# A change to a kernel

A Trainium2 kernel in raw Bass. Each change is traced through the code before it is run; then its result is given, and at the end why.

## The inputs

The reference program's inputs, by name, type and shape:

~~~text
L0_attn_x: float32 [4, 512, 128]
L0_attn_qkv_w: float32 [384, 128]
L0_attn_proj_w: float32 [128, 128]
L0_attn_proj_b: float32 [128]
L0_attn_slopes: float32 [16]
L0_ffn_w1_w: float32 [512, 128]
L0_ffn_w1_s: float32 [512]
L0_ffn_w2_w: float32 [512, 128]
L0_ffn_w2_s: float32 [512]
L0_ffn_h1_w: float32 [512, 512]
L0_ffn_h1_s: float32 [512]
L0_ffn_h2_w: float32 [512, 512]
L0_ffn_h2_s: float32 [512]
L0_ffn_w3_w: float32 [128, 512]
L0_ffn_w3_s: float32 [128]
L1_attn_ln_w: float32 [128]
L1_attn_ln_b: float32 [128]
L1_attn_proj_W: float32 [128, 128]
L1_attn_proj_b: float32 [128]
L1_attn_fconv_W: float32 [128, 128]
L1_attn_fconv_b: float32 [128]
L1_attn_bconv_W: float32 [128, 128]
L1_attn_bconv_b: float32 [128]
L1_attn_deltaBC_W: float32 [96, 128]
L1_attn_dt_W: float32 [128, 64]
L1_attn_dt_b: float32 [128]
L1_attn_A_log: float32 [128, 16]
L1_attn_D: float32 [128]
L1_ffn_w_router: float32 [8, 128]
L1_ffn_w_gate: float32 [256, 128]
L1_ffn_w_down: float32 [8, 128, 256]
L2_attn_Mq: float32 [128, 512]
L2_attn_Mk: float32 [128, 512]
L2_attn_Mv: float32 [128, 128]
L2_ffn_r1_w: float32 [64, 134]
L2_ffn_r1_b: float32 [64]
L2_ffn_r2_w: float32 [32, 64]
L2_ffn_w_up: float32 [32, 512, 128]
L2_ffn_w_down: float32 [32, 128, 256]
L2_ffn_a_up: float32 [16, 256, 128]
L2_ffn_a_down: float32 [16, 128, 128]
L3_attn_w_q: float32 [128, 128]
L3_attn_w_k: float32 [128, 128]
L3_attn_w_v: float32 [128, 128]
L3_attn_w_o: float32 [128, 128]
L3_ffn_gate_weight: float32 [8, 128]
L3_ffn_W1: float32 [8, 128, 512]
L3_ffn_b1: float32 [8, 512]
L3_ffn_W2: float32 [8, 512, 128]
L3_ffn_b2: float32 [8, 128]
L3_ffn_Ws1: float32 [128, 512]
L3_ffn_bs1: float32 [512]
L3_ffn_Ws2: float32 [512, 128]
L3_ffn_bs2: float32 [128]
~~~

## The kernel

This version passes the check below. Parts that the changes do not touch are left out, as marked.

~~~python
import concourse.bass as bass
from concourse import mybir
from contextlib import ExitStack
import numpy as np
F32 = mybir.dt.float32
BF16 = mybir.dt.bfloat16
I32 = mybir.dt.int32
U32 = mybir.dt.uint32
ALU = mybir.AluOpType
ACT = mybir.ActivationFunctionType
AX = mybir.AxisListType
B = 4
N = 512
# ... lines 14 to 22 left out
class Core:
# ... lines 24 to 32 left out
    def flag(self, name):
        ctx = self.ctx if self.stage_ctx is None else self.stage_ctx
        handle = ctx.enter_context(self.nc.semaphore(name))
        if self.stage_ctx is not None:
            self.stage_flags.append(handle)
# ... lines 38 to 53 left out
def wait(engine, semaphore, value):
    if value > 0:
        engine.wait_ge(semaphore, value)
def keep_busy(core, pe, out, times):
    rows, size = out.shape
    for _ in range(times):
        core.nc.tensor.matmul(out, core.nothing[:, 0:rows], core.ones_row[:, 0:size], start=True, stop=True)
def layernorm_stage(core, xT, tag, out=None, prefetch=None, wide_range=False, busy=True):
# ... lines 62 to 66 left out
    with ExitStack() as mem:
# ... lines 68 to 81 left out
        def _(pe):
# ... lines 83 to 92 left out
            if busy:
                pe.wait_ge(logvar_ready, done + 1)
                keep_busy(core, pe, var[:, 0:N], 2)
# ... lines 96 to 134 left out
QT = N // P
# ... lines 136 to 140 left out
GROUP = 4
GROUPS = HEADS // GROUP
ALL_GROUPS = B * GROUPS
HEAD_PAIRS = HEADS // 2
VPAD = 32
# ... lines 146 to 152 left out
GROUP_STEPS = GROUP // 2 * QT
BATCH_STEPS = GROUP_STEPS * GROUPS
ATT_STEPS = BATCH_STEPS * B
U = 2 * GROUP_STEPS
RING_BANKS = 3
PRODUCTS_AT = (5, 7, 13, 15)
VALUES_AT = 29
TURN_AT = (9, 17, 25, 1)
LAST_TURN_AT = 0
NORM_AT = (27, 3, 11, 19)
HEADS_AT = 21
OUT_AT = 23
# ... lines 165 to 185 left out
def attend(core, A, xT, tag, M, alibi, loads):
    nc = core.nc
    LAG, SUM_LAG, PROB_RING = (13, 2, 4) if alibi else (14, 3, 6)
# ... lines 189 to 204 left out
    v_ps_ready = flag("v_ps")
    v_kept = flag("v_kept")
    scores_ready = flag("scores")
    least_ready = flag("least")
    least_turned_ps = flag("least_turned_ps")
    turned_kept = flag("turned_kept")
    split_step = flag("split_step")
    least_split = flag("least_split")
    least_placed = [flag(f"least_placed{n}") for n in range(2)]
    turned_ready = flag("turned_scores")
    probs_ready = flag("probs")
    sums_ready = flag("sums")
    values_kept = flag("values_kept")
    values_turned = flag("values_turned")
    inverse_ready = flag("inverse")
    normalised = flag("normalised")
    heads_turned = flag("heads_turned")
    headsT_kept = flag("headsT_kept")
    out_ready = flag("out_ready")
    added = flag("added")
    if alibi:
        slopes_loaded = flag("slopes_loaded")
        tables_loaded = flag("tables_loaded")
        slope_step = flag("slope_step")
        q_cleared = flag("q_cleared")
        k_cleared = flag("k_cleared")
        factors_ready = flag("factors")
        alibi_ready = flag("alibi")
        diag_ready = flag("diag")
        bias_ready = flag("bias_ready")
    else:
        minus_set = flag("minus_set")
        minus_placed = flag("minus_placed")
    def between(i):
        steps = [t for t in TURN_AT[:3] + NORM_AT[:1] if i < B]
        if i > 0:
            steps += (TURN_AT[3] if i < B else LAST_TURN_AT,) + NORM_AT[1:] + (HEADS_AT, OUT_AT)
        if i + 1 < B:
            steps += PRODUCTS_AT + (VALUES_AT,)
        return steps
# ... lines 245 to 254 stand in the diff
            return ALL_GROUPS - 1
        if s in TURN_AT:
            return GROUPS * i + (TURN_AT.index(s) if s != TURN_AT[-1] else -1)
        return GROUPS * i + (0 if s == NORM_AT[0] else NORM_AT.index(s) - GROUPS)
    def turns(s):
        return s in TURN_AT or s == LAST_TURN_AT
    with ExitStack() as mem:
        if alibi:
            stack = core.sb(mem, f"{tag}_stack", [LEAST_AT + LOWER_ROWS, 2, HEADS, N], BF16)
        else:
            stack = core.sb(mem, f"{tag}_stack", [P, 2, HEAD_PAIRS, N], BF16)
            minus = core.sb(mem, f"{tag}_minus", [LEAST_ROWS, N], BF16)
        vpad = core.sb(mem, f"{tag}_vpad", [P, 2, KT, HEADS, VWIDE])
        prod = core.sb(mem, f"{tag}_prod", [C, 2, 2, N])
        parts = core.sb(mem, f"{tag}_p", [C, 2, 3, N], BF16)
        least = core.sb(mem, f"{tag}_least_sb", [P, 2, U])
        least_turned = core.sb(mem, f"{tag}_least_turned", [U, 2, P])
        least_rest = core.sb(mem, f"{tag}_least_rest", [U, P])
        least_parts = core.sb(mem, f"{tag}_least_parts", [U, 2, LEAST_ROWS, P], BF16)
        probs = core.sb(mem, f"{tag}_probs_sb", [P, PROB_RING, 2, N])
        values = core.sb(mem, f"{tag}_values_sb", [P, 2, N])
        inverse = core.sb(mem, f"{tag}_inv", [P, 2, QT * GROUP])
        heads = core.sb(mem, f"{tag}_o", [P, QT, C])
        headsT = core.sb(mem, f"{tag}_oT", [C, N])
        if alibi:
            window = core.sb(mem, f"{tag}_window", [P, WINDOW])
            slopes = core.sb(mem, f"{tag}_slopes", [P, HEADS])
            slope_parts = core.sb(mem, f"{tag}_slope_parts", [P, 3, HEADS])
            slope_part = core.sb(mem, f"{tag}_slope_part", [P, 3, HEADS], BF16)
            slope_rest = core.sb(mem, f"{tag}_slope_rest", [P, HEADS])
            which = core.sb(mem, f"{tag}_which", [P, 2, 4])
            pattern = core.sb(mem, f"{tag}_pattern", [P, 2, N])
            factor = core.sb(mem, f"{tag}_factor", [P, 2, HEADS])
            steps_table = core.sb(mem, f"{tag}_steps", [P, P], BF16)
            slopes_diag = core.sb(mem, f"{tag}_slopes_diag", [P, 3, HEADS, P], BF16)
            bias = core.sb(mem, f"{tag}_bias", [P, HEADS, WINDOW])
            biased = core.sb(mem, f"{tag}_biased", [P, 2, N])
            spacer = core.sb(mem, f"{tag}_spacer", [1, U])
        s_ps = core.ps(mem, f"{tag}_s_ps", [P, 4, N])
        t_ps = core.ps(mem, f"{tag}_t_ps", [P, RING_BANKS, N])
        o_ps = core.ps(mem, f"{tag}_o_ps", [P, N])
        block = mem.enter_context(core.block())
        def wait(engine, semaphore, value):
            if value > 0:
                engine.wait_ge(semaphore, value)
        def bank(*use):
            return t_ps[:, use_of[use] % RING_BANKS, :]
        def unit(e, u):
            return (2 * (u // QT) + e) * QT + u % QT if alibi else e * GROUP_STEPS + u
# ... lines 304 to 309 left out
        def products_bank(i, n):
            return s_ps[:, n, :] if i == 0 else bank("between", i - 1, PRODUCTS_AT[n])
        @block.sync
        def _(sp):
# ... lines 314 to 319 left out
            def load(k):
                i, g = divmod(k, GROUPS)
# ... lines 322 to 399 left out
        def _(pe):
            def free_bank(*use):
# ... lines 402 to 404 left out
                kind, i, s = uses[n]
                if kind == "turned":
                    wait(pe, probs_ready, 2 * i + s + 1)
                elif turns(s):
                    wait(pe, turned_kept, group_at(i, s) + 1)
                elif s in NORM_AT:
                    wait(pe, normalised, group_at(i, s) + 1)
                elif s in PRODUCTS_AT:
                    wait(pe, products, 4 * (i + 1) + PRODUCTS_AT.index(s) + 1)
                elif s == VALUES_AT:
                    wait(pe, v_kept, i + 2)
                elif s == HEADS_AT:
                    wait(pe, headsT_kept, i)
                elif s == OUT_AT:
                    wait(pe, added, i)
            def project_values(i):
                free_bank("between", i - 1, VALUES_AT)
                for t in range(KT):
                    at = (i * KT + t) * P
                    last = nc.tensor.matmul(bank("between", i - 1, VALUES_AT)[:, t * C:(t + 1) * C], xT[:, at:at + P],
                                            wqkv[:, 4, :], start=True, stop=True)
                last.then_inc(v_ps_ready, 1)
            def score(x, e):
                k, u = divmod(x, GROUP_STEPS)
                pair, t = divmod(u, QT)
                if e == 0:
                    if u == 0:
                        wait(pe, loaded[k % GROUPS], 16 * (2 if alibi else 4) * (k // GROUPS + 1))
                    if x == 0:
                        wait(pe, products, 4)
                if alibi:
                    wait(pe, least_ready, 2 * x + e - 3)
                elif e == 0:
                    wait(pe, least_ready, x - 1)
                made = nc.tensor.matmul(s_ps[:, 2 * (x % 2) + e, :],
                                        operand(0, k, pair, e, SCORE_ROWS)[:, t * P:(t + 1) * P],
                                        operand(1, k, pair, e, SCORE_ROWS), start=True, stop=True)
                if alibi or e == 1:
                    made.then_inc(scores_ready, 1)
            def turned(y, e):
                k, u = divmod(y, GROUP_STEPS)
                t, pair = divmod(u, 2)
                h = GROUP * (k % GROUPS) + 2 * pair + e
                out = bank("turned", y, e)
                if y == 0 and e == 0 and not alibi:
                    wait(pe, minus_placed, 32)
                if u == 0 and e == 0:
                    wait(pe, least_placed[k % 2], 16 * LEAST_ROWS * (k // 2 + 1))
                    if alibi and k < GROUPS:
                        wait(pe, diag_ready, k + 1)
                        wait(pe, tables_loaded, 48)
                free_bank("turned", y, e)
                last = nc.tensor.matmul(out, operand(1, k, pair, e, TURNED_ROWS)[:, t * P:(t + 1) * P],
                                        operand(0, k, pair, e, TURNED_ROWS), start=True, stop=not alibi)
                if alibi:
                    for r in range(3):
                        last = nc.tensor.matmul(out[:, t * P:(t + 1) * P], slopes_diag[:, r, h, :],
                                                steps_table[:, :], start=False, stop=(r == 2))
                last.then_inc(turned_ready, 1)
            def sum_values(z):
                k, t = divmod(z, KT)
                i, g = divmod(k, GROUPS)
                wait(pe, probs_ready, 4 * z + 4)
                if t == 0:
                    wait(pe, values_kept, k)
                    if g == 0:
                        wait(pe, v_kept, i + 1)
                for h in range(GROUP):
                    y = 2 * z + h // 2
                    last = nc.tensor.matmul(o_ps[h * VPAD:h * VPAD + VWIDE, :], vpad[:, i % 2, t, g * GROUP + h, :],
                                            probs[:, y % PROB_RING, h % 2, :], start=(t == 0), stop=(t == KT - 1))
                last.then_inc(sums_ready, 1)
            def make_between(i, s):
                if s == VALUES_AT:
                    project_values(i + 1)
                    return
                out = bank("between", i, s)
                free_bank("between", i, s)
                if turns(s):
                    k = group_at(i, s)
                    wait(pe, least_ready, (U if alibi else GROUP_STEPS) * (k + 1))
                    nc.tensor.transpose(out[0:U, 0:P], least[:, k % 2, :], core.ident[:, :]) \
                        .then_inc(least_turned_ps, 1)
                if s in PRODUCTS_AT:
                    if alibi:
                        wait(pe, core.more_x_loaded, 16)
                    nc.tensor.matmul(out, wqkv[:, PRODUCTS_AT.index(s), :], xT[:, cols(i + 1)],
                                     start=True, stop=True).then_inc(products_ps, 1)
                if s in NORM_AT:
                    k = group_at(i, s)
                    wait(pe, values_kept, k + 1)
                    for t in range(QT):
                        last = nc.tensor.transpose(out[:, t * P:(t + 1) * P], values[:, k % 2, t * P:(t + 1) * P],
                                                   core.ident[:, :])
                    last.then_inc(values_turned, 1)
                if s == HEADS_AT:
                    wait(pe, normalised, GROUPS * i)
                    for t in range(QT):
                        last = nc.tensor.transpose(out[:, t * P:(t + 1) * P], heads[:, t, :], core.ident[:, :])
                    last.then_inc(heads_turned, 1)
                if s == OUT_AT:
                    wait(pe, headsT_kept, i)
                    wait(pe, out_w_loaded, 32)
                    nc.tensor.matmul(out, wproj[:, :], headsT[:, :], start=True, stop=True).then_inc(out_ready, 1)
            wait(pe, w_loaded, 16)
            if alibi:
                wait(pe, core.x_loaded, 16)
            for n in range(4):
                nc.tensor.matmul(products_bank(0, n), wqkv[:, n, :], xT[:, cols(0)],
                                 start=True, stop=True).then_inc(products_ps, 1)
# ... lines 515 to 533 stand in the diff
                if 0 <= z < ATT_STEPS and z % 2 == 1:
                    sum_values(z // 2)
                if s in between(i):
# ... lines 537 to 542 stand in the diff
                wait(act, rotated, i + 1)
                wait(act, stored, 16 * 6 * i)
                nc.scalar.activation(parts[:, :, 0, :], prod[:, :, 0, :], ACT.Copy).then_inc(high, 1)
            def copy_middle(i):
                wait(act, rest, i + 1)
                nc.scalar.activation(parts[:, :, 1, :], prod[:, :, 0, :], ACT.Copy).then_inc(middle, 1)
            def keep_v(i):
                wait(act, v_ps_ready, i + 1)
                if i < 2:
                    wait(act, pads_set, 2)
                else:
                    wait(act, sums_ready, KT * GROUPS * (i - 1))
                nc.scalar.activation(vpad[:, i % 2, :, :, 0:HD],
                                     bank("between", i - 1, VALUES_AT).rearrange("p (t h d) -> p t h d", t=KT, h=HEADS),
                                     ACT.Copy).then_inc(v_kept, 1)
            def make_bias(h):
                nc.scalar.activation(bias[:, h, :], window[:, :], ACT.Copy,
                                     scale=slopes[:, h:h + 1]).then_inc(bias_ready, 1)
            def make_alibi(h):
                below = slice(LEAST_AT, LEAST_AT + LOWER_ROWS)
                wait(act, factors_ready, 2)
                for a in range(2):
                    nc.scalar.activation(stack[below, a, h, :], pattern[below, a, :], ACT.Copy,
                                         scale=factor[below, a, h:h + 1]).then_inc(alibi_ready, 1)
            def keep_least(k, src):
                wait(act, least_turned_ps, k + 1)
                wait(act, least_split, k - 1)
                nc.scalar.activation(least_turned[:, k % 2, :], src[0:U, 0:P], ACT.Copy).then_inc(turned_kept, 1)
            def exps(y, e):
                wait(act, turned_ready, 2 * y + e + 1)
                if e == 0:
                    wait(act, sums_ready, (y - PROB_RING) // 2 + 1)
                nc.scalar.activation(probs[:, y % PROB_RING, e, :], bank("turned", y, e), ACT.Exp,
                                     scale=-1.0).then_inc(probs_ready, 1)
            def keep_values(k):
                wait(act, values_turned, k - 1)
                wait(act, sums_ready, KT * (k + 1))
                nc.scalar.activation(values[:, k % 2, :], o_ps[:, :], ACT.Copy).then_inc(values_kept, 1)
            nc.scalar.preload_act_table_set("natural_log_exp_and_others")
            if alibi:
                wait(act, slopes_loaded, 32)
                for h in range(GROUP):
                    make_bias(h)
            copy_high(0)
            keep_v(0)
            copy_middle(0)
            if alibi:
                wait(act, tables_loaded, 48)
                for h in range(GROUP):
                    make_alibi(h)
                for h in range(GROUP, 2 * GROUP):
                    make_bias(h)
                for h in range(GROUP, 2 * GROUP):
                    make_alibi(h)
            for x in range(TOTAL):
                i, s = divmod(x, BATCH_STEPS)
                y = x - LAG
                z = y - SUM_LAG
                if alibi and x < GROUP:
                    make_bias(2 * GROUP + x)
                if alibi and GROUP <= x < 2 * GROUP:
                    make_alibi(GROUP + x)
                if alibi and 11 <= x < 11 + GROUP:
                    make_bias(x + 1)
                if alibi and 15 <= x < 15 + GROUP:
                    make_alibi(x - 3)
# ... lines 609 to 618 stand in the diff
                        copy_high(i + 1)
                    if s == 19:
                        copy_middle(i + 1)
                    if s == VALUES_AT + 1:
                        keep_v(i + 1)
                if i > 0 and s == HEADS_AT + 1:
                    wait(act, heads_turned, i)
                    nc.scalar.activation(headsT[:, :], bank("between", i, HEADS_AT), ACT.Copy).then_inc(headsT_kept, 1)
        @block.vector
        def _(dve):
            done = [0]
            def then(instruction):
                instruction.then_inc(slope_step, 1)
                done[0] += 1
                dve.wait_ge(slope_step, done[0])
            def rotate(i, n):
                wait(dve, products_ps, 4 * i + n + 1)
                if n == 0:
                    wait(dve, low, i)
                nc.vector.tensor_tensor(prod[:, n // 2, n % 2, :], products_bank(i, n), rope[:, n, :],
                                        ALU.mult).then_inc(products, 1)
            def add_products(i):
                wait(dve, products, 4 * i + 4)
                nc.vector.tensor_tensor(prod[:, :, 0, :], prod[:, :, 0, :], prod[:, :, 1, :],
                                        ALU.add).then_inc(rotated, 1)
            def least_of(x):
                k, u = divmod(x, GROUP_STEPS)
                pair, t = divmod(u, QT)
                if u == 0:
                    wait(dve, turned_kept, k - 1)
                if alibi:
                    for e in range(2):
                        h = GROUP * (k % GROUPS) + 2 * pair + e
                        n = unit(e, u)
                        wait(dve, scores_ready, 2 * x + e + 1)
                        wait(dve, bias_ready, h + 1)
                        wait(dve, least_ready, 2 * x + e - 1)
                        nc.vector.memset(spacer[:, n:n + 1], 0.0)
                        at = (QT - 1 - t) * P
                        nc.vector.tensor_tensor_reduce(
                            out=biased[:, e, :], in0=s_ps[:, 2 * (x % 2) + e, :], in1=bias[:, h, at:at + N],
                            scale=1.0, scalar=3.0e38, op0=ALU.add, op1=ALU.min,
                            accum_out=least[:, k % 2, n:n + 1]).then_inc(least_ready, 1)
                else:
                    wait(dve, scores_ready, x + 1)
                    both = slice(unit(0, u), unit(1, u) + 1, GROUP_STEPS)
                    nc.vector.tensor_reduce(least[:, k % 2, both], s_ps[:, 2 * (x % 2):2 * (x % 2) + 2, :], axis=AX.X,
                                            op=ALU.min).then_inc(least_ready, 1)
            def normalise(k, src):
                i, g = divmod(k, GROUPS)
                wait(dve, values_turned, k + 1)
                if g == 0:
                    wait(dve, heads_turned, i)
                sums = src.rearrange("p (n d) -> p n d", d=VPAD)
                nc.vector.reciprocal(inverse[:, k % 2, :], sums[:, :, HD]).then_inc(inverse_ready, 1)
                wait(dve, inverse_ready, k + 1)
                mine = heads[:, :, g * GROUP * HD:(g + 1) * GROUP * HD].rearrange("p t (h d) -> p t h d", d=HD)
                sums = src.rearrange("p (t h d) -> p t h d", t=QT, d=VPAD)
                weights = inverse[:, k % 2, :].rearrange("p (t h) -> p t h", t=QT).unsqueeze(3) \
                    .to_broadcast([P, QT, GROUP, HD])
                nc.vector.tensor_tensor(mine, sums[:, :, :, 0:HD], weights, ALU.mult).then_inc(normalised, 1)
            def add(i):
                wait(dve, out_ready, i)
                wait(dve, out_w_loaded, 32)
                nc.vector.scalar_tensor_tensor(out=xT[:, cols(i - 1)], in0=bank("between", i, OUT_AT), scalar=bproj[:, 0:1],
                                               in1=xT[:, cols(i - 1)], op0=ALU.add, op1=ALU.add).then_inc(added, 1)
            nc.vector.memset(o_ps[:, :], 0.0).then_inc(sums_cleared, 1)
            if alibi:
                nc.vector.memset(stack[0:LEAST_AT, 0, :, :], 0.0).then_inc(q_cleared, 1)
            wait(dve, rope_loaded, 16)
            for n in range(4):
                rotate(0, n)
            add_products(0)
            wait(dve, high, 1)
            nc.vector.tensor_tensor(prod[:, :, 0, :], prod[:, :, 0, :], parts[:, :, 0, :],
                                    ALU.subtract).then_inc(rest, 1)
            wait(dve, middle, 1)
            nc.vector.tensor_tensor(parts[:, :, 2, :], prod[:, :, 0, :], parts[:, :, 1, :],
                                    ALU.subtract).then_inc(low, 1)
            if alibi:
                wait(dve, slopes_loaded, 32)
                then(nc.vector.tensor_scalar(slope_rest[:, :], slopes[:, :], 8.0, None, ALU.mult))
                for n in range(3):
                    then(nc.vector.tensor_copy(slope_part[:, n, :], slope_rest[:, :]))
                    then(nc.vector.tensor_copy(slope_parts[:, n, :], slope_part[:, n, :]))
                    if n < 2:
                        then(nc.vector.tensor_tensor(slope_rest[:, :], slope_rest[:, :], slope_parts[:, n, :],
                                                     ALU.subtract))
                wait(dve, tables_loaded, 48)
                for a in range(2):
                    then(nc.vector.tensor_scalar(factor[:, a, :], slope_parts[:, 0, :], which[:, a, 0:1],
                                                 which[:, a, 3:4], ALU.mult, ALU.add))
                    then(nc.vector.scalar_tensor_tensor(out=factor[:, a, :], in0=slope_parts[:, 1, :],
                                                        scalar=which[:, a, 1:2], in1=factor[:, a, :],
                                                        op0=ALU.mult, op1=ALU.add))
                    nc.vector.scalar_tensor_tensor(out=factor[:, a, :], in0=slope_parts[:, 2, :],
                                                   scalar=which[:, a, 2:3], in1=factor[:, a, :],
# ... lines 716 to 733 stand in the diff
            def split_least(k):
                part = [least_parts[:, k % 2, r, :] for r in range(LEAST_ROWS)]
                whole = least_turned[:, k % 2, :]
                def then(instruction):
                    instruction.then_inc(split_step, 1)
                    done[0] += 1
                    wait(pool, split_step, done[0])
                wait(pool, turned_kept, k + 1)
                wait(pool, least_placed[k % 2], 16 * LEAST_ROWS * (k // 2))
                then(nc.gpsimd.tensor_copy(part[0], whole))
                then(nc.gpsimd.tensor_tensor(least_rest[:, :], whole, part[0], ALU.subtract))
                then(nc.gpsimd.tensor_copy(part[1], least_rest[:, :]))
                nc.gpsimd.tensor_tensor(part[2], least_rest[:, :], part[1], ALU.subtract).then_inc(least_split, 1)
            def take_high(i):
                wait(pool, high, i + 1)
                nc.gpsimd.tensor_tensor(prod[:, :, 0, :], prod[:, :, 0, :], parts[:, :, 0, :],
                                        ALU.subtract).then_inc(rest, 1)
            def take_middle(i):
                wait(pool, middle, i + 1)
                nc.gpsimd.tensor_tensor(parts[:, :, 2, :], prod[:, :, 0, :], parts[:, :, 1, :],
                                        ALU.subtract).then_inc(low, 1)
            if alibi:
                nc.gpsimd.memset(stack[0:LEAST_AT, 1, :, :], 0.0).then_inc(k_cleared, 1)
            else:
                nc.gpsimd.memset(minus[:, :], -1.0).then_inc(minus_set, 1)
            nc.gpsimd.memset(vpad[:, :, :, :, :], 0.0).then_inc(pads_set, 1)
            wait(pool, pads_set, 1)
            nc.gpsimd.memset(vpad[:, :, :, :, HD:HD + 1], 1.0).then_inc(pads_set, 1)
            if alibi:
                wait(pool, factors_ready, 2)
                shape = [P, 3, GROUP, P]
                for g in range(GROUPS):
                    mine = slice(g * GROUP, (g + 1) * GROUP)
                    nc.gpsimd.tensor_tensor(slopes_diag[:, :, mine, :],
                                            core.ident[:, :].unsqueeze(1).unsqueeze(1).to_broadcast(shape),
                                            slope_parts[:, :, mine].unsqueeze(3).to_broadcast(shape),
                                            ALU.mult).then_inc(diag_ready, 1)
            for x in range(TOTAL):
                i, s = divmod(x, BATCH_STEPS)
                if turns(s) and s in between(i):
                    split_least(group_at(i, s))
# ... lines 775 to 798 left out
def gated_and_ssm_stage(core, A, xT):
    nc = core.nc
    with ExitStack() as mem:
# ... lines 802 to 951 left out
        def _(pe):
# ... lines 953 to 1000 left out
            def spread_b(p):
                i, n = divmod(p, STATES)
# ... lines 1003 to 1008 left out
            def spread_c(p):
                i, n = divmod(p, STATES)
# ... lines 1011 to 1015 left out
            def add_up(p):
                i, n = divmod(p, STATES)
# ... lines 1018 to 1027 left out
            def centre(j, bank):
                wait(pe, added, j + 1)
                nc.tensor.matmul(bank, core.centre[:, :], xT[:, cols(j)], start=True,
                                 stop=True).then_inc(norm_centred, 1)
            def variance(j, bank):
                wait(pe, norm_squared, j + 1)
                nc.tensor.matmul(bank, core.avg[:, :], norm_square[:, :], start=True, stop=True).then_inc(norm_var, 1)
# ... lines 1035 to 1112 left out
        def _(act):
            def prepare(j, s):
# ... lines 1115 to 1148 left out
                if j == 2 and s == LAST_CENTRE:
                    wait(act, norm_centred, B)
                    wait(act, normed, B - 1)
                    nc.scalar.activation(centred[:, :], prep, ACT.Copy).then_inc(norm_kept, 1)
# ... lines 1153 to 1194 left out
            def double(j):
                wait(act, normed, j + 1)
                wait(act, added_up, j - 1)
                nc.scalar.activation(doubled[:, j % 2, :], xT[:, cols(j)], ACT.Copy, scale=2.0).then_inc(doubled_ready, 1)
            def keep_rank(j):
                wait(act, rank_ps_ready, j + 1)
                nc.scalar.activation(rank[:, :], prep, ACT.Copy).then_inc(rank_ready, 1)
            def keep_part(j, n):
                wait(act, bc_ps_ready, BC_PARTS * j + n + 1)
                wait(act, placed, 16 * BRANCHES * (BC_PARTS * (j - 1) + n + 1))
                nc.scalar.activation(parts[:, n, :], prep[0:BRANCHES * BC, :], ACT.Copy).then_inc(part_ready, 1)
# ... lines 1206 to 1236 left out
            def keep_b(p):
                wait(act, b_ready, p + 1)
                wait(act, input_ready, p - B_RING + 1)
                nc.scalar.activation(bs[:, p % B_RING, :, :], b_ps, ACT.Copy).then_inc(b_kept, 1)
            def decays(p):
                i, n = divmod(p, STATES)
# ... lines 1243 to 1485 left out
def moe_experts(core, xT, wr, tri, ones, iota, loaded, wg, wd, w_loaded):
# ... lines 1487 to 1500 left out
    turned = core.flag("m_turned")
    added = core.flag("m_added")
    with ExitStack() as mem:
# ... lines 1504 to 1525 left out
        def _(pe):
# ... lines 1527 to 1543 left out
            def turn(n):
                i, t = divmod(n, NT)
# ... lines 1546 to 1548 left out
                nc.tensor.transpose(t_ps[i % 2][:, t * P:(t + 1) * P], mixed[:, n % 2, :],
                                    core.ident[:, :]).then_inc(turned, 1)
# ... lines 1551 to 1560 left out
            for n in range(TT + 1):
# ... lines 1562 to 1565 left out
                if n == TT - 1:
                    keep_busy(core, pe, hid_ps[0][:, :], 3)
# ... lines 1568 to 1582 left out
        def _(dve):
# ... lines 1584 to 1622 left out
            def mix(n):
                dve.wait_ge(y_ready, n + 1)
                if n >= 2:
                    dve.wait_ge(turned, n - 1)
# ... lines 1627 to 1636 left out
            def add(i):
                dve.wait_ge(turned, NT * (i + 1))
# ... lines 1639 to 1647 left out
HTOK = N // QH
Q_UNITS = QH * HTOK // P
# ... lines 1650 to 1652 left out
Q_HEADS = B * QH
Q_BANKS = 6
Q_HALF = QH // 2
# ... lines 1656 to 1665 left out
def query_softmax(core, xT, weights):
# ... lines 1667 to 1688 left out
    with ExitStack() as mem:
# ... lines 1690 to 1698 left out
        sums = core.sb(mem, "q_sums", [P, Q_HEADS, Q_UNITS])
# ... lines 1700 to 1702 left out
        o_ps = core.ps(mem, "q_o_ps", [C, Q_HALF, 2, HTOK])
        p_ps = core.ps(mem, "q_p_ps", [P, N])
        block = mem.enter_context(core.block())
        def wait(engine, semaphore, value):
            if value > 0:
                engine.wait_ge(semaphore, value)
# ... lines 1709 to 1722 left out
        def _(pe):
            def prepare(j, s):
# ... lines 1725 to 1732 left out
                if 4 <= s < 4 + PROJS:
# ... lines 1734 to 1738 left out
                    a, b = divmod(n, Q_UNITS)
# ... lines 1740 to 1749 left out
            def scores(g):
                i, s = divmod(g, Q_SLOTS)
                h, t = divmod(s, Q_PAIRS)
# ... lines 1753 to 1763 left out
            def outputs(d):
# ... lines 1765 to 1767 left out
                for u in range(Q_UNITS):
                    for b in range(4):
                        place = (2 * b + Q_HALF * (u % 2)) % QH
                        last = nc.tensor.matmul(o_ps[b * 32:(b + 1) * 32, d % Q_HALF, :, :],
# ... lines 1772 to 1776 left out
            for s in range(Q_SLOTS):
                prepare(0, s)
                if s in (0, 2):
                    keep_busy(core, pe, s_ps[:, Q_BANKS - 1, :], 1 if s == 0 else 2)
# ... lines 1781 to 1789 left out
        def _(act):
            def prepare(j, s):
# ... lines 1792 to 1797 left out
                if s == 4 + PROJS:
                    wait(act, v_ps_ready, j + 1)
                    nc.scalar.activation(v[:, j % 2, :, :, :],
                                         p_ps[:, :].rearrange("p (h u d) -> p u h d", h=QH, u=Q_UNITS),
                                         ACT.Copy).then_inc(v_kept, 1)
# ... lines 1803 to 1805 left out
            for g in range(Q_GROUPS):
                d, t = divmod(g, Q_PAIRS)
# ... lines 1808 to 1810 left out
                for e in range(2):
                    u = 2 * t + e
                    nc.scalar.activation(probs[:, d % Q_RING, u, :], score_banks(g)[:, e, :], ACT.Exp,
                                         bias=most[:, g, e:e + 1],
                                         accum_out=sums[:, d, u:u + 1]).then_inc(probs_ready, 1)
# ... lines 1816 to 1818 left out
        def _(pool):
# ... lines 1820 to 1834 left out
            for g in range(Q_GROUPS):
                d, t = divmod(g, Q_PAIRS)
# ... lines 1837 to 1842 left out
        def _(dve):
            def keep(j, n):
                wait(dve, proj_ready, PROJS * j + n + 1)
                a, b = divmod(n, Q_UNITS)
# ... lines 1847 to 1863 left out
            def invert(d):
                wait(dve, probs_ready, Q_UNITS * (d + 1))
                nc.vector.reciprocal(inverse[:, d, :], sums[:, d, :]).then_inc(inverse_ready, 1)
            def add(n):
                wait(dve, out_ready, Q_HALF * (n + 1))
                x = xT[:, cols(n, Q_HALF * HTOK)].rearrange("p (h t) -> p h t", h=Q_HALF)
                nc.vector.scalar_tensor_tensor(out=x, in0=o_ps[:, :, 0, :], scalar=mask[:, 0:1], in1=x,
                                               op0=ALU.mult, op1=ALU.add).then_inc(even_added, 1)
                wait(dve, even_added, n + 1)
                nc.vector.scalar_tensor_tensor(out=x, in0=o_ps[:, :, 1, :], scalar=mask[:, 1:2], in1=x,
# ... lines 1874 to 1877 left out
            for g in range(Q_GROUPS):
                i, s = divmod(g, Q_SLOTS)
                d, t = divmod(g, Q_PAIRS)
# ... lines 1881 to 1951 left out
def sparse_route(core, A, xT, xt, weights, iota, chunk, loaded, fetch_at, gone, rows_dram, results_dram,
# ... lines 1953 to 1961 left out
    turned = core.flag("x_turned")
# ... lines 1963 to 1990 left out
    with ExitStack() as mem:
# ... lines 1992 to 1998 left out
        score = core.sb(mem, "x_score_sb", [P, TT, E])
# ... lines 2000 to 2042 left out
        def _(pe):
# ... lines 2044 to 2048 left out
            def turn(i):
# ... lines 2050 to 2054 left out
                last.then_inc(turned, 1)
            def sums(i):
# ... lines 2057 to 2080 left out
            for k in range(B + 2):
# ... lines 2082 to 2086 left out
                if 1 <= k <= B:
                    sums(k - 1)
                if k >= 2:
                    hidden(k - 2)
            for t in range(TT):
                i, j = divmod(t, CT)
# ... lines 2093 to 2101 left out
            for n in range(0, SELECT_STEPS, 2):
                pe.wait_ge(selected, n + 1)
                keep_busy(core, pe, sums_ps[0][:, :], 1)
# ... lines 2105 to 2114 left out
            keep_busy(core, pe, sums_ps[0][:, :], 3)
        @block.scalar
        def _(act):
# ... lines 2118 to 2122 left out
            for i in range(B):
# ... lines 2124 to 2128 left out
                act.wait_ge(turned, i + 1)
                nc.scalar.activation(xt[:, i * CT:(i + 1) * CT, 0:C], a_ps[:, :].rearrange("p (t c) -> p t c", c=C),
                                     ACT.Copy).then_inc(kept, 1)
# ... lines 2132 to 2139 left out
            nc.scalar.activation(probs[:, :, :], score[:, :, :], ACT.Exp).then_inc(exp_ready, 1)
# ... lines 2141 to 2149 left out
        def _(dve):
# ... lines 2151 to 2178 left out
            for i in range(B):
                some = slice(i * CT, (i + 1) * CT)
                last = nc.vector.tensor_tensor(score[:, some, :], logits_of(i), spread(most[:, some], E), ALU.subtract)
# ... lines 2182 to 2229 left out
            for n in range(CAP // 8):
                before = merged[:, 0, :] if n == 0 else left[:, :]
                select(nc.vector.max(best[:, :], before))
                select(nc.vector.match_replace(left[:, :], best[:, :], before, TAKEN))
# ... lines 2234 to 2252 left out
def sparse_experts(core, xT, rows_dram, results_dram, wu, wd, wau, wad, slot_expert, fetch_at, gone,
# ... lines 2254 to 2265 left out
    turned = core.flag("x_slots_turned")
# ... lines 2267 to 2285 left out
    with ExitStack() as mem:
# ... lines 2287 to 2333 left out
        def _(pe):
            def turn(g):
                for r in tiles_into(g):
                    wait(pe, kept, r - 1)
                    pe.wait_ge(fetched[r % AHEAD], 16 * (r // AHEAD + 1))
                    nc.tensor.transpose(t_ps[r % 2][:, 0:P], got[:, r, 0:C], core.ident[:, :]).then_inc(turned, 1)
                    if r == 0:
                        keep_busy(core, pe, up_ps[2][:, :], 1)
            def up(n):
                g, kind = divmod(n, KINDS)
# ... lines 2344 to 2355 left out
            def down(n):
                g, kind = divmod(n, KINDS)
# ... lines 2358 to 2375 left out
            keep_busy(core, pe, up_ps[2][:, :], 5)
            turn(0)
            pe.wait_ge(w_loaded, 16 * 8)
            for n in range(UNITS):
                g, kind = divmod(n, KINDS)
# ... lines 2381 to 2390 left out
            keep_busy(core, pe, up_ps[2][:, :], 9)
# ... lines 2392 to 2397 left out
        def _(act):
            def result(g):
                for k, r in enumerate(tiles_out(g)):
                    act.wait_ge(weighed, r // PERIOD_TILES + 1)
                    act.wait_ge(back_ready, tiles_out(g)[-1] + 1)
                    nc.scalar.activation(results[:, r, :], back_ps[:, k * P:(k + 1) * P], ACT.Copy,
                                         scale=weight[:, 0, r:r + 1]).then_inc(result_ready, 1)
            for n in range(UNITS):
                g, kind = divmod(n, KINDS)
# ... lines 2407 to 2413 left out
        def _(dve):
            def keep(g):
                for r in tiles_into(g):
                    dve.wait_ge(turned, r + 1)
# ... lines 2418 to 2442 left out
            for n in range(UNITS):
                g, kind = divmod(n, KINDS)
# ... lines 2445 to 2478 left out
def choice_stage(core, A, xT, out=None):
# ... lines 2480 to 2507 left out
def choice(core, xT, W, loaded, shared_loaded, first_loaded, w_loaded, out):
# ... lines 2509 to 2541 left out
    with ExitStack() as mem:
# ... lines 2543 to 2561 left out
        before = core.sb(mem, "c_before", [P, E])
# ... lines 2563 to 2593 left out
        def _(pe):
# ... lines 2595 to 2608 left out
            def up(n):
                i, e = divmod(n, E)
# ... lines 2611 to 2623 left out
            def spread_gates(n):
                i, e = divmod(n, E)
# ... lines 2626 to 2630 left out
            def down(n):
                i, e = divmod(n, E)
# ... lines 2633 to 2681 left out
        def _(act):
            def copy_y(i):
                wait(act, shared_down_ready, CH_HT * (i + 1))
                nc.scalar.activation(kept[:, cols(i)], y_ps[:, :], ACT.Copy).then_inc(y_copied, 1)
# ... lines 2686 to 2691 left out
            def cast_gates(i):
                wait(act, gates_copied, i + 1)
                nc.scalar.activation(gates_b[:, cols(i)], gates[:, cols(i)], ACT.Copy).then_inc(gates_cast, 1)
# ... lines 2695 to 2725 left out
        def _(dve):
# ... lines 2727 to 2781 left out
            then(nc.vector.tensor_tensor_scan(before[:, :], core.ones_row[:, 0:E], places[:, TT - 1, :], 0.0,
                                              ALU.mult, ALU.add))
            then(nc.vector.tensor_tensor(before[:, :], before[:, :], places[:, TT - 1, :], ALU.subtract))
            then(nc.vector.tensor_tensor(places[:, :, :], places[:, :, :], totals[:, :, :], ALU.subtract))
            then(nc.vector.tensor_tensor(places[:, :, :], places[:, :, :], places_ps[:, 0, :, :], ALU.add))
            then(nc.vector.tensor_tensor(places[:, :, :], places[:, :, :],
                                         before[:, :].unsqueeze(1).to_broadcast([P, TT, E]), ALU.add))
# ... lines 2789 to 2971 left out
        core = Core(nc, ctx)
        xT = core.sb(ctx, "xT", [C, T])
        core.ident = core.sb(ctx, "ident", [P, P])
        core.avg = core.sb(ctx, "avg", [P, P])
        core.eps = core.sb(ctx, "eps", [P, 1])
        core.one = core.sb(ctx, "one", [P, 1])
        core.centre = core.sb(ctx, "centre", [P, P])
        core.ones_row = core.sb(ctx, "ones_row", [P, N])
        core.nothing = core.sb(ctx, "nothing", [P, P])
        core.x_loaded = core.flag("x_loaded")
        core.more_x_loaded = core.flag("more_x_loaded")
        def load_more_x(sp):
            sp.dma_start(xT[:, N:], A["x"][:, N:]).then_inc(core.more_x_loaded, 16)
        core.load_more_x = load_more_x
# ... lines 2986 to 3025 left out
~~~

## The check

Each version is built for the chip and then run in the instruction-level simulator with its race detector on. The run must end, and the outputs must be finite and agree with the reference within bounds. A version can fail by a data race, a semaphore race, a deadlock, NaN or inf, wrong values, a read of memory that it has not written, or a refusal by the build. The simulator fills memory that was never written with NaN and refuses most reads of bytes that still belong to an earlier tile.

## Change 1, to the kernel above

~~~diff
--- before.py
+++ after.py
@@ -245,10 +245,9 @@
     TOTAL = ATT_STEPS + BATCH_STEPS
     uses = [("between", -1, VALUES_AT)]
     for x in range(TOTAL):
-        if 0 <= x - LAG < ATT_STEPS:
-            uses += [("turned", x - LAG, 0), ("turned", x - LAG, 1)]
-        if x % BATCH_STEPS in between(x // BATCH_STEPS):
-            uses.append(("between", x // BATCH_STEPS, x % BATCH_STEPS))
+        tiles = [("turned", x - LAG, 0), ("turned", x - LAG, 1)] if 0 <= x - LAG < ATT_STEPS else []
+        others = [("between", x // BATCH_STEPS, x % BATCH_STEPS)] if x % BATCH_STEPS in between(x // BATCH_STEPS) else []
+        uses += tiles + others if alibi else others + tiles
     use_of = {use: n for n, use in enumerate(uses)}
     def group_at(i, s):
         if s == LAST_TURN_AT:
@@ -515,19 +514,17 @@
             project_values(0)
             wait(pe, sums_cleared, 1)
             keep_busy(core, pe, o_ps[:, :], 11 if alibi else 10)
-            for x in range(TOTAL):
+            def tiles_first(x):
                 i, s = divmod(x, BATCH_STEPS)
                 y = x - LAG
                 z = y - SUM_LAG
-                if x == LAG and alibi:
+                if x == LAG:
                     keep_busy(core, pe, o_ps[:, :], 4)
                 if x < ATT_STEPS:
                     score(x, 0)
-                    if not alibi:
-                        score(x, 1)
                 if 0 <= y < ATT_STEPS:
                     turned(y, 0)
-                if alibi and x < ATT_STEPS:
+                if x < ATT_STEPS:
                     score(x, 1)
                 if 0 <= y < ATT_STEPS:
                     turned(y, 1)
@@ -537,6 +534,31 @@
                     make_between(i, s)
                 elif x < LAG:
                     keep_busy(core, pe, o_ps[:, 0:N // 2], 1)
+            def sums_first(x):
+                i, s = divmod(x, BATCH_STEPS)
+                y = x - LAG
+                z = y - SUM_LAG
+                sums = 0 <= z < ATT_STEPS and z % 2 == 1
+                if sums:
+                    sum_values(z // 2)
+                if s in between(i):
+                    make_between(i, s)
+                if not sums and x < ATT_STEPS:
+                    score(x, 0)
+                    score(x, 1)
+                if 0 <= y < ATT_STEPS:
+                    turned(y, 0)
+                    turned(y, 1)
+                if sums and x < ATT_STEPS:
+                    score(x, 0)
+                    score(x, 1)
+                if s not in between(i) and x < LAG:
+                    keep_busy(core, pe, o_ps[:, 0:N // 2], 1)
+            for x in range(TOTAL):
+                if alibi:
+                    tiles_first(x)
+                else:
+                    sums_first(x)
         @block.scalar
         def _(act):
             def copy_high(i):
@@ -609,10 +631,13 @@
                 before = (x - 1) // BATCH_STEPS, (x - 1) % BATCH_STEPS
                 if x > 0 and turns(before[1]) and before[1] in between(before[0]):
                     keep_least(group_at(*before), bank("between", *before))
+                group_done = 0 <= z < ATT_STEPS and z % GROUP_STEPS == GROUP_STEPS - 1
+                if group_done and not alibi:
+                    keep_values(z // GROUP_STEPS)
                 if 0 <= y < ATT_STEPS:
                     exps(y, 0)
                     exps(y, 1)
-                if 0 <= z < ATT_STEPS and z % GROUP_STEPS == GROUP_STEPS - 1:
+                if group_done and alibi:
                     keep_values(z // GROUP_STEPS)
                 if i + 1 < B:
                     if s == 16:
@@ -716,18 +741,18 @@
                                                    op0=ALU.mult, op1=ALU.add).then_inc(factors_ready, 1)
             for x in range(TOTAL):
                 i, s = divmod(x, BATCH_STEPS)
-                if x < ATT_STEPS:
+                if alibi and x < ATT_STEPS:
                     least_of(x)
-                if s not in between(i):
-                    continue
-                if s in PRODUCTS_AT:
+                if s in between(i) and s in PRODUCTS_AT:
                     rotate(i + 1, PRODUCTS_AT.index(s))
                     if s == PRODUCTS_AT[-1]:
                         add_products(i + 1)
-                if s in NORM_AT:
+                if s in between(i) and s in NORM_AT:
                     normalise(group_at(i, s), bank("between", i, s))
-                if s == OUT_AT:
+                if s in between(i) and s == OUT_AT:
                     add(i)
+                if not alibi and x < ATT_STEPS:
+                    least_of(x)
         @block.gpsimd
         def _(pool):
             done = [0]
~~~

### Trace

1. The hunks in order.
   - `uses`: for `not alibi`, the between use of step x now comes before the two turned tiles of that step. This remaps the `t_ps` banks (ring of 3) and what `free_bank` waits for.
   - PE loop: alibi runs `tiles_first`. Non-alibi runs `sums_first`: sums, between, then scores and turned tiles. It touches `o_ps`, `s_ps`, `t_ps`.
   - PE: `keep_busy(..., 4)` stays at `x == LAG`, within alibi.
   - ACT: non-alibi `keep_values` moves before `exps(y, 0)`. It touches `values`, `o_ps`, `values_kept`.
   - DVE: non-alibi `least_of(x)` moves after the step's rotate, normalise and add. It touches `least`, `s_ps`, `least_ready`.

2. Numbers. QT = 4 and GROUP_STEPS = 2*4 = 8. `TURN_AT` and `NORM_AT` each name four groups, so GROUPS = 4, BATCH_STEPS = 32, ATT_STEPS = 128, TOTAL = 160. Non-alibi has LAG 14, SUM_LAG 3, PROB_RING 6, so y = x-14 and z = x-17. Sums fall on even x. Between steps are odd, except LAST_TURN_AT at x = 128.

3. Alibi path. `tiles_first` keeps score(x,0), turned(y,0), score(x,1), turned(y,1), sums, between. `x == LAG` matches the old condition. `uses += tiles + others` is the old order. On DVE, `least_of` still comes first and the guards are equivalent. `keep_values` stays after exps. Nothing changes for alibi.

4. Does `score(x, e)` still protect `s_ps`? Non-alibi has `wait(pe, least_ready, x - 1)` at e == 0. At x = 2 it waits for 1, which is least_of(0), the reader of banks 0 and 1. At x = 30 it waits for 29, which is least_of(28). The value does not depend on issue order, so reuse is ordered.

5. Does the DVE move close a cycle? At x = 5, PE issues the product matmul before score(5). DVE runs least_of(4), then rotate(1,0), which waits for `products_ps` 5 and `low` 1. Then least_of(5) waits for `scores_ready` 6. PE supplies `products_ps` 5 and `scores_ready` 6 in the same order. At x = 27, normalise(0) waits for `values_turned` 1, and PE needs only `values_kept` 1 and a free bank. No cycle here.

6. Does the moved `keep_values` hang? For k = 0, z = 7 and x = 24. It waits for `sums_ready` 4. PE at x = 24 issues sum_values(3) first, which waits for `probs_ready` 16, i.e. exps(7), issued on ACT at step 21. `keep_values(0)` can then run before turned(10,0). The next overwriter of `o_ps`, sum_values(4) at x = 26, waits for `values_kept` 1. Closed.

7. Probs ring. exps(6,0) at x = 20 waits for `sums_ready` (6-6)//2+1 = 1. sum_values(0) is at z = 1, x = 18. For y = 16 at x = 30 it waits for 6. sum_values(5) has z = 11, x = 28. Closed.

8. The bank ring under the new order. `bank` is `use_of[use] % RING_BANKS`, so each use must follow the consumer of the use three back. The start of `free_bank` is left out, but its printed branches give the wait per consumer. For a between use at n in step x, the following uses are turned(x-14,0) = n+1, turned(x-14,1) = n+2, turned(x-13,0) = n+3, as the next step has no between use. So turned(x-13,0), in step x+1, waits for the consumer of the between tile from step x. In the old order the between use followed both tiles, so its third successor was one step later or the next between use.

9. Turn tiles first. At x = 25 the transpose is at n and turned(12,0) at x = 26 waits for `turned_kept` 3. ACT runs `keep_least` at x = 26 before `exps(12, 0)`. The consumer needs only `least_turned_ps` and an older `least_split`. This closes because it precedes the exps.

10. Norm and product tiles. For x = 27, turned(14,0) at x = 28 waits for `normalised` 1, which DVE produces at step 27 before least_of(27). For x = 5 and x = 7 no turned tiles exist yet. For x = 13 and 15, the rotates are DVE work at their own step, ahead of `least_of`. PE has already issued score(x-1). None blocks.

11. Value tile at x = 29, i = 0. `project_values(1)` writes use n. turned(15,0) is n+1, turned(15,1) is n+2, and at x = 30 turned(16,0) is n+3, the same bank. The branch `elif s == VALUES_AT: wait(pe, v_kept, i + 2)` demands `v_kept` 2. keep_v(0) gave 1 before the loop. Who gives 2? `if s == VALUES_AT + 1: keep_v(i + 1)` on ACT, in step 30.

12. Is `keep_v(1)` before or after `exps(16, 0)` on ACT? The hunk shows keep_least, the new keep_values, `exps(y, 0)`, `exps(y, 1)`, and only then `if i + 1 < B:`, under which the kernel has copy_high, copy_middle and `keep_v(i + 1)`. exps(16,0) begins with `wait(act, turned_ready, 2 * y + e + 1)`, i.e. 33. That 33rd increment comes from turned(16,0). PE holds turned(16,0) until `v_kept` 2, and ACT holds `keep_v(1)` behind `exps(16, 0)`. Both queues are in order and no other instruction increments either semaphore, so the cycle is closed.

13. Could anything break it? PE at even x = 30 issues sum_values(6) first (z = 13), which waits for `probs_ready` 28, exps(13), already done. Score(30) is after the turned tiles and does not help. The Trainium skill's PSUM page says the ScalarE queue is strict FIFO, so keep_v cannot overtake. In the old order n+3 of the value use was turned(17,0) at x = 31, after ACT step 30, so the old layout had no cycle.

14. A second instance: HEADS_AT = 21 for i > 0. turned at s = 22 needs `headsT_kept` i, whose copy is at `s == HEADS_AT + 1` after the exps. It forms the same cycle at x = 54, later than x = 30.

15. Weighing. Accesses up to x = 29 are ordered by value-based waits, and no race was found there. The cycle at x = 30 in the non-alibi attention holds on every schedule. The forecast is a hang: PE waiting for `v_kept` 2, ACT waiting for `turned_ready` 33.

Verdict before the run: it deadlocks (chance of passing: 4 in 100).

### Result

The version deadlocked.

~~~text
DeadlockException: Deadlock detected!
simulate(): machine quiescent with 42 timeline(s) still parked — deadlock:
  core 0 I-12590: parked on SemWait { wait: SyncWait { sync_type: semaphore, id: 182, ant_name: Some("a3_least_split"), wait_mode: sem_ge_imm, wait_value: Some(4), wait_reg: None }, receive_overhead_ns: 0 }
  core 0 I-12969: parked on SemWait { wait: SyncWait { sync_type: semaphore, id: 188, ant_name: Some("a3_v_kept"), wait_mode: sem_ge_imm, wait_value: Some(2), wait_reg: None }, receive_overhead_ns: 29 }
  core 0 I-14331: parked on SemWait { wait: SyncWait { sync_type: semaphore, id: 179, ant_name: Some("a3_turned_scores"),
~~~

## Trying a fix

Step 12 found this: I-12969 is parked on `a3_v_kept` 2, and I-14331 on `a3_turned_scores`, whose value is cut. The repair must put `keep_v` ahead of that step's `exps`, and likewise the `headsT` copy of step 14. `a3_least_split` 4 is likely a later consequence.

~~~diff
--- before.py
+++ after.py
@@ -601,4 +601,10 @@
                 wait(act, sums_ready, KT * (k + 1))
                 nc.scalar.activation(values[:, k % 2, :], o_ps[:, :], ACT.Copy).then_inc(values_kept, 1)
+            def keep_between(i, s):
+                if i + 1 < B and s == VALUES_AT + 1:
+                    keep_v(i + 1)
+                if i > 0 and s == HEADS_AT + 1:
+                    wait(act, heads_turned, i)
+                    nc.scalar.activation(headsT[:, :], bank("between", i, HEADS_AT), ACT.Copy).then_inc(headsT_kept, 1)
             nc.scalar.preload_act_table_set("natural_log_exp_and_others")
             if alibi:
@@ -635,4 +641,6 @@
                 if group_done and not alibi:
                     keep_values(z // GROUP_STEPS)
+                if not alibi:
+                    keep_between(i, s)
                 if 0 <= y < ATT_STEPS:
                     exps(y, 0)
@@ -645,9 +653,6 @@
                     if s == 19:
                         copy_middle(i + 1)
-                    if s == VALUES_AT + 1:
-                        keep_v(i + 1)
-                if i > 0 and s == HEADS_AT + 1:
-                    wait(act, heads_turned, i)
-                    nc.scalar.activation(headsT[:, :], bank("between", i, HEADS_AT), ACT.Copy).then_inc(headsT_kept, 1)
+                if alibi:
+                    keep_between(i, s)
         @block.vector
         def _(dve):
~~~

At x = 30 `keep_v(1)` needs `v_ps_ready` 2, which PE supplies at x = 29, so `v_kept` 2 arrives before `turned(16, 0)` needs it. The `headsT` copy at x = 54 needs only `heads_turned` 1 from x = 53. `keep_least` already precedes the exps, and the DVE consumers run in the between step itself. Alibi keeps its order. The remaining risk is a left-out wait in the sync or Pool code, or a race that the hang hid. Chance of passing: 90 in 100.

The patched version passed the check.

The run confirms that non-alibi attention now ends and passes the check; the patched version was not run on a chip. The patch cures the fault: it moves two ACT copies ahead of the exps and adds no wait. It gives up only the old place of the exps before those copies in the non-alibi steps with `s` = 22 and `s` = 30, and keeps every part of the change. The `headsT` move was not tested alone.

## Why change 1 failed

The deciding rule comes from the code: an in-order stream cannot reach an increment that stands behind a wait depending on it. Before the change, use n+3 of the value tile was turned(17,0) at x = 31, after ACT's step 30, so the copy could stand behind that step's exps.

A chip would hang too: the cycle lies in the program order, the skill's PSUM page calls ScalarE's queue strict FIFO, and its TensorE page keeps matmuls in program order.

The trace in hindsight. The forecast was right, by the real cause. Step 12 decided it, on the bank count of steps 8 and 11, and these hold. One clause of step 8 is wrong without effect: in the old order the third successor was not "the next between use" once the turned tiles run. It is turned(x-12,0), at step x+2. The new-order count of step 8 also needs turned tiles at step x. At x = 13 there are none yet, so there n+1 and n+2 are the two tiles of x = 14, and n+3 is the product use of x = 15. That use waits for `products` 7, which DVE gives in step 13, so this too has no effect.

Step 8 rested on the left-out start of `free_bank`; the parked `a3_v_kept` value 2 agrees with a distance of three uses but does not prove it. Step 2 took GROUPS = 4 from tuple lengths, and KT = 4 in step 6 is likewise not printed.

Step 14's second cycle recounts correctly: the heads tile of x = 53 shares its bank with turned(40,0) at x = 54, which waits for `headsT_kept` 1, while the copy stood behind the exps. The failing run stopped before reaching it. The patched version does not have it, because `keep_between` makes that copy at x = 54 before the exps.

To carry over. When a change reorders uses of a shared PSUM ring, recount which use takes each bank next, and check that the engine emptying the old tile issues that copy before it waits for the new tile or for anything that depends on the new tile.
